# A change to a kernel

A Trainium2 kernel in raw Bass. Each change is traced through the code before it is run; then its result is given, and at the end why.

## The inputs

From the reference program:

~~~python
kernel_name = 'mk_early_fusion_embed_d1_tok_img768_r4_2b1ecd'
~~~

The reference program's inputs, by name, type and shape:

~~~text
x: float32 [64, 3, 224, 224]
x_txt: int32 [64, 32]
L0_tok_ln_gamma: float32 [3840]
L0_tok_ln_beta: float32 [3840]
L0_tok_W: float32 [3840, 192]
L0_tok_b: float32 [192]
L0_txt_tok_table: float32 [50257, 192]
L0_txt_pos_table: float32 [16, 192]
L0_txt_carry_W: float32 [192, 192]
L0_attn_Wqkv_w: float32 [576, 192]
L0_attn_Wqkv_b: float32 [576]
L0_attn_Wproj_w: float32 [192, 192]
L0_attn_Wproj_b: float32 [192]
L0_ffn_w1: float32 [768, 192]
L0_ffn_g1: float32 [192]
L0_ffn_w2: float32 [192, 768]
L0_ffn_g2: float32 [768]
~~~

## The kernel

This version passes the check below. Parts that the changes do not touch are left out, as marked.

~~~python
from contextlib import ExitStack
import concourse.bass as bass
from concourse import mybir
F32 = mybir.dt.float32
BF16 = mybir.dt.bfloat16
F16 = mybir.dt.float16
I32 = mybir.dt.int32
ALU = mybir.AluOpType
ACT = mybir.ActivationFunctionType
AX_X = mybir.AxisListType.X
IMAGES, CH, SIDE, PATCH = 64, 3, 224, 16
GRID = SIDE // PATCH
IMG_TOK, TXT_TOK, DIM = GRID * GRID, 32, 192
TOK = IMG_TOK + TXT_TOK
SHIFTS = 5
PATCH_DIM = PATCH * PATCH * SHIFTS * CH
HEADS, HD = 12, 16
HIDDEN = 4 * DIM
BASE = 16
ROWS_A = 8
TA = ROWS_A * GRID
TBI = IMG_TOK - TA
TB = TOK - TA
HALF = DIM // 2
GROUPS, PER = 3, 4
OFFS = PATCH // 2 + 1
LO, HI = CH * (PATCH + 2), 64 + CH * (PATCH + 2)
SK = TOK + TB
NCH = HIDDEN // 128
MAGIC16 = 1536.0
# ... lines 31 to 45 stand in the diff
    with ctx:
        def sb(name, shape, dt=F32):
            return ctx.enter_context(nc.sbuf_tensor(name, shape, dt))
        def sem(name):
            return ctx.enter_context(nc.semaphore(name))
# ... lines 51 to 59 left out
        ident = consts[:, 0:128]
        mult, mult_root = consts[:, 256:256 + OFFS], consts[:, 256 + OFFS:256 + MULT]
# ... lines 62 to 69 stand in the diff
        front_st = sb("front_st", [128, 16])
        ln_st = sb("ln_st", [128, 32])
        tok_t = sb("tok_t", [128, 2, DIM])
        xn = sb("xn", [128, 2, DIM])
        xnT = sb("xnT", [128, 2, TOK])
        wq_pad = sb("wq_pad", [128, 2, GROUPS, 128])
# ... lines 76 to 90 stand in the diff
        w2t = sb("w2t", [128, NCH, DIM], F16)
        isw = sb("isw", [128, 10])
        colsum = sb("colsum", [128, 3])
        idx = sb("idx", [128, IMAGES * TXT_TOK // 128], I32)
# ... lines 95 to 127 left out
        gel = part(probs_f, 0, 4 * HIDDEN).rearrange("p (b t d) -> p b t d", b=2, t=2)
# ... lines 129 to 131 left out
        q1 = part(xpix[0][:, :], 768, DIM).bitcast(F16).rearrange("p (t d) -> p t d", t=2)
        q1T = part(xpix[0][:, :], 960, 2 * TB).bitcast(F16).rearrange("p (t c k) -> p t c k", t=2, c=2)
        q2T = part(xpix[0][:, :], 1192, NCH * TB).bitcast(F16).rearrange("p (t c k) -> p t c k", t=2, c=NCH)
        v2 = part(xpix[1][:, :], 0, 4 * HIDDEN).rearrange("p (b t d) -> p b t d", b=2, t=2)
# ... lines 136 to 144 stand in the diff
        s_setw = sem("setup_weights_loaded")
        s_gam = sem("gamma_loaded")
# ... lines 147 to 166 left out
        s_statrd = sem("patch_stats_read")
        s_front = sem("patch_products_ready")
        s_tokrd = sem("patch_products_read")
# ... lines 170 to 176 left out
        s_xts = sem("normalised_transposed_copied")
        s_qp = sem("queries_ready")
        s_vp = sem("values_ready")
# ... lines 180 to 187 stand in the diff
        s_mt = sem("maxima_transposed")
        s_aux = sem("mask_and_maxima_copied")
        s_s2 = sem("scores_ready")
        s_p = sem("probabilities_ready")
        s_o = sem("attended_ready")
        s_oc = sem("attended_copied")
        s_at = sem("attended_normalised")
        s_z = sem("projection_ready")
        s_h2 = sem("attention_added")
# ... lines 197 to 205 left out
        f_v2 = sem("gelu_weighted")
# ... lines 207 to 212 left out
        f_vc = sem("vector_chain_ffn")
        s_apart = {eng: sem(f"waits_apart_{name}") for eng, name in ((nc.vector, "vector"), (nc.gpsimd, "pool"))}
# ... lines 215 to 227 stand in the diff
        def apart(eng):
            eng.sem_inc(s_apart[eng], 1)
# ... lines 230 to 232 left out
        def _(sp):
            sp.dma_start(consts[:, :], cf).then_inc(s_const, 16)
            sp.dma_start(cb_f, cb).then_inc(s_const, 16)
# ... lines 236 to 270 left out
            for c in range(2):
                rows = slice(c * HALF, (c + 1) * HALF)
                sp.dma_start(smallw[0:HALF, c, :], carry[rows, :]).then_inc(s_setw, 16)
                sp.dma_start(smallw[0:HALF, 2 + c, :], qkv_w[rows, :]).then_inc(s_setw, 16)
                sp.dma_start(smallw[0:HALF, 4 + c, :], proj_w[rows, :]).then_inc(s_setw, 16)
                sp.dma_start(w2n[0:HALF, c * HIDDEN:(c + 1) * HIDDEN], w2[rows, :]).then_inc(s_ffw, 16)
            sp.dma_start(rowb[0:1, 0:DIM], tok_b.rearrange("(a d) -> a d", a=1)).then_inc(s_setw, 16)
            sp.dma_start(posn[0:BASE, :], pos).then_inc(s_setw, 16)
            sp.dma_start(g1_b[:, :], g1.partition_broadcast(128)).then_inc(s_setw, 16)
            sp.dma_start(g2_b[:, :], g2.partition_broadcast(128)).then_inc(s_setw, 16)
            sp.wait_ge(s_zero, 5)
            sp.dma_start(bias_q[HALF:HALF + 1, :], qkv_b[0:DIM].rearrange("(a d) -> a d", a=1)).then_inc(s_setw, 16)
            for g in range(GROUPS):
                lo = PER * HD * g
                sp.dma_start(wq_pad[HALF:HALF + 1, 0, g, :].rearrange("p (j d) -> p j d", j=PER)[:, :, 0:HD],
                             qkv_b[lo:lo + PER * HD].rearrange("(a j d) -> a j d", a=1, j=PER)).then_inc(s_setw, 16)
# ... lines 287 to 290 left out
            def load_pixels(n, par):
                buf = xpix[par][:, :].rearrange("p (h w) -> p h w", h=GRID)
                rows = x[bass.ds(n, 1)].rearrange("a c (h i) w -> (a c) i h w", i=PATCH)
                for first, col in ((0, 0), (64, 1)):
                    for c in range(CH):
                        sp.dma_start(buf[first + PATCH * c:first + PATCH * (c + 1), :, 0:SIDE - col],
                                     rows[c][:, :, col:]).then_inc(s_x[par], 16)
                    sp.dma_start(buf[first + 48:first + 51, 1:GRID, 0:SIDE - col],
                                 rows[:, PATCH - 1, 0:GRID - 1, col:]).then_inc(s_x[par], 16)
                    sp.dma_start(buf[first + 51:first + 54, 0:GRID - 1, 0:SIDE - col],
                                 rows[:, 0, 1:GRID, col:]).then_inc(s_x[par], 16)
            sp.wait_ge(s_pad, 3)
            load_pixels(0, 0)
            sp.wait_ge(s_vset, V_SETUP)
            for k in range(4):
                dst = h_all[TBI:TB, :].rearrange("p (g k t d) -> p g k t d", k=4, t=2, d=DIM)[:, :, k, 1, :]
                sp.dma_start(dst, gath[32 * k:32 * k + 32, :, :]).then_inc(s_text, 16)
            sp.wait_ge(s_pad, 4)
            load_pixels(1, 1)
            def next_pixels(m, par):
# ... lines 311 to 330 stand in the diff
                    sp.dma_start(out[bass.ds(n, 1), lo:hi, :].rearrange("a t d -> (a t) d"),
                                 y[0:hi - lo, tile, :]).then_inc(f_out, 16)
            sp.wait_ge(f_out, 32 * IMAGES)
# ... lines 334 to 336 left out
        def _(pool):
# ... lines 338 to 346 left out
            def sides(m, par, count):
                pool.wait_ge(s_x[par], 16 * XDMA * count)
                edge = [t.rearrange("p (h w) -> p h w", h=GRID) for t in (side[par][:, :], xpix[par][:, :])]
                src = edge[1][:, :, PATCH - 1:SIDE - 1:PATCH]
                after(pool, s_lrstd, m)
                apart(pool)
                nc.gpsimd.tensor_copy(edge[0][0:LO, :, 1:GRID], src[0:LO]).then_inc(s_side, 1)
                pool.wait_ge(s_side, 2 * m + 1)
                apart(pool)
                nc.gpsimd.tensor_copy(edge[0][64:HI, :, 0:GRID - 1], src[64:HI]).then_inc(s_side, 1)
                pool.wait_ge(s_side, 2 * m + 2)
            def add_squares(m):
                pool.wait_ge(s_sq, m + 1)
                after(pool, s_stat, m)
                for k, (out_, a, b) in enumerate(((xsq[0:HI, 0:4, :], xsq[0:HI, 0:4, :], xsq[0:HI, 4:8, :]),
                                                  (xsq[0:HI, 0:2, :], xsq[0:HI, 0:2, :], xsq[0:HI, 2:4, :]),
                                                  (xsq[0:HI, 0, :], xsq[0:HI, 0, :], xsq[0:HI, 1, :]),
                                                  (ssq_sb[0:HI, :], xsq[0:HI, 0, :], xsq[0:HI, 8, :]))):
                    nc.gpsimd.tensor_tensor(out_, a, b, ALU.add).then_inc(s_ssq, 1)
                    pool.wait_ge(s_ssq, 4 * m + k + 1)
            def roots(m):
                pool.wait_ge(s_fvar, m + 1)
                nc.gpsimd.tensor_tensor(front_st[:, 8:10], front_st[:, 6:8], expo[:, 0:2],
                                        ALU.pow).then_inc(s_frstd, 1)
                pool.wait_ge(s_lvar, m + 1)
                nc.gpsimd.tensor_tensor(ln_st[:, 18:20], ln_st[:, 16:18], expo[:, 0:2],
                                        ALU.pow).then_inc(s_lrstd, 1)
            pool.wait_ge(s_pad, 3)
            pool.wait_ge(s_gath, 16 * N_G)
            sides(0, 0, 1)
            pool.wait_ge(s_tset, T_SETUP)
# ... lines 378 to 395 stand in the diff
                    nc.gpsimd.tensor_tensor(ff_st[:, b, 20:24], ff_st[:, b, 16:20], expo[:, 0:4],
                                            ALU.pow).then_inc(f_r1, 1)
                if not (isinstance(i, int) and (i < 0 or i >= IMAGES)):
                    after(pool, f_q2, i - 1)
                    for tile, P in enumerate((TA, TB)):
                        pool.wait_ge(f_g, 2 * i + tile + 1)
                        if tile == 0:
# ... lines 403 to 410 stand in the diff
            ffn_step(1, 1)
            ffn_step(2, 0)
            ffn_step(3, 1)
            with pool.Fori(2, PAIRS - 1) as t:
# ... lines 415 to 420 left out
        def _(dve):
            V = nc.vector
            steps = [0]
            def step(ins):
                steps[0] += 1
                ins.then_inc(s_vset, 1)
                dve.wait_ge(s_vset, steps[0])
# ... lines 428 to 434 left out
            step(V.memset(gel_sum[:, :, :], 1.0))
            step(V.memset(xnT[HALF:HALF + 1, :, :], 1.0))
# ... lines 437 to 442 stand in the diff
            step(V.tensor_copy(ident_h[:, :], ident))
            step(V.tensor_copy(w_eff[:, :, DIM:DIM + 1], mult.unsqueeze(2)))
# ... lines 445 to 532 left out
            links = [0, None]
            def link(ins):
                links[0] += 1
                ins.then_inc(s_vc, 1)
                dve.wait_ge(s_vc, links[1] + links[0])
            def front(m, between=None):
# ... lines 539 to 545 left out
                last.then_inc(s_statrd, 1)
                dve.wait_ge(s_statrd, m + 1)
# ... lines 548 to 553 left out
                last.then_inc(s_tokrd, 1)
                dve.wait_ge(s_tokrd, m + 1)
# ... lines 556 to 568 left out
                V.tensor_scalar(ln_st[:, 16:18], ln_st[:, 13:16:2], EPS_LN, None, ALU.add).then_inc(s_lvar, 1)
# ... lines 570 to 572 left out
                after(dve, s_xt, m)
                for tile, P in enumerate((TA, TB)):
                    last = V.tensor_scalar(xn[0:P, tile, :], h_all[0:P, hcols(m, tile)],
                                           ln_st[0:P, 12 + 2 * tile:13 + 2 * tile],
# ... lines 577 to 638 stand in the diff
                flinks[0] += 1
                ins.then_inc(f_vc, 1)
                dve.wait_ge(f_vc, flinks[1] + flinks[0])
            def ffn_step(i, b, new=True, mid=True, last_=True, skipped=0):
# ... lines 643 to 673 left out
                if last_:
# ... lines 675 to 677 left out
                    for tile, P in enumerate((TA, TB)):
                        end = V.scalar_tensor_tensor(y[0:P, tile, :], ps[0:P, 1, tile * 256:tile * 256 + DIM],
# ... lines 680 to 687 left out
                if new or mid:
# ... lines 689 to 694 left out
                    V.scalar_tensor_tensor(st[:, 36:40], st[:, 32:36], 127.0, st[:, 20:24],
                                           ALU.mult, ALU.mult).then_inc(f_sc, 1)
# ... lines 697 to 704 left out
            dve.wait_ge(s_h2, IMAGES)
# ... lines 706 to 719 left out
        def _(act):
            A = nc.scalar.activation
            def edge_squares(m, par, count):
                act.wait_ge(s_x[par], 16 * XDMA * count)
                after(act, s_ssq, 4 * m)
                act.wait_ge(s_side, 2 * (m + 1))
                pixels = xpix[par][0:HI, :].rearrange("p (t m e) -> p e m t", m=8, e=2)[:, 0]
                for o in (0, 7):
                    A(xsq[0:HI, o, :], pixels[:, o, :], ACT.Square, scale=mult_root[0:HI, o:o + 1])
                A(xsq[0:HI, 8, :], side[par][0:HI, :], ACT.Square, scale=mult_root[0:HI, 8:9])
# ... lines 730 to 783 stand in the diff
                act.wait_ge(s_wsrc[s], 16 * W_LOADS[s])
                for j in range(PATCH):
                    last = A(wraw[s][0:CH * PATCH, j, :], wraw[s][0:CH * PATCH, j, :], ACT.Copy,
# ... lines 787 to 790 left out
            spare = ps[:, 1:4, :].rearrange("p b k -> p (b k)")
            A(spare[:, 0:NCH * DIM], w1n, ACT.Abs, accum_out=colsum[:, 0:1]).then_inc(s_abs, 1)
            act.wait_ge(s_abs, 1)
            A(spare[0:HALF, 0:2 * HIDDEN], w2n[0:HALF], ACT.Abs, accum_out=colsum[0:HALF, 1:2]).then_inc(s_abs, 1)
# ... lines 795 to 809 stand in the diff
                    act.wait_ge(f_sc, i + 2)
                    after(act, f_t2, i - 1)
                ins = A(q2[0:P, tile, :], v2[0:P, 1 - b, tile, :], ACT.Copy, bias=MAGIC16,
# ... lines 813 to 815 left out
            def ffn_step(i, b, new=True, mid=True):
                m, j = i + 1, i - 1
                if new:
                    act.wait_ge(f_t1, m + 1)
                    after(act, f_m1, 2 * m)
                    for tile, P in enumerate((TA, TB)):
                        src = bank16(0, 4 * TB, F16).rearrange("p (t c k) -> p t c k", t=2, c=2)
# ... lines 823 to 834 left out
                if mid:
                    act.wait_ge(f_t2, j + 1)
                    after(act, f_m2, j)
                    for tile, P in enumerate((TA, TB)):
                        src = bank16(6 + tile, NCH * TB, F16).rearrange("p (c k) -> p c k", c=NCH)
# ... lines 840 to 847 left out
            act.wait_ge(s_h2, IMAGES)
# ... lines 849 to 860 left out
        def _(pe):
            MM, TR = nc.tensor.matmul, nc.tensor.transpose
            def patches(m, par, count, first, end):
                if first == 0:
                    pe.wait_ge(s_x[par], 16 * XDMA * count)
                    pe.wait_ge(s_side, 2 * (m + 1))
                    after(pe, s_tokrd, m)
                for i in range(first, end):
                    tile, o = i // OFFS, i % OFFS
                    lo, P = ((0, TA), (TA, TBI))[tile]
                    if o < 8:
                        src = xpix[par][0:HI, :].rearrange("p (t k) -> p t k", k=PATCH)[:, lo:lo + P, 2 * o]
                    else:
                        src = side[par][0:HI, lo:lo + P]
                    last = MM(ps_tok[tile][0:P, :], src, w_eff[0:HI, o, :], start=(o == 0), stop=(o == OFFS - 1))
                if end == 2 * OFFS:
                    last.then_inc(s_front, 1)
# ... lines 878 to 890 left out
            for g in range(GROUPS):
                for r in range(2):
                    lo = (g % 2) * DIM + r * HALF
# ... lines 894 to 897 left out
            pe.wait_ge(s_vset, READY2)
            for c in range(2):
                dst = bank16(6 + c, HIDDEN, F16)
# ... lines 901 to 904 left out
            pe.wait_ge(s_vset, READY2 + 8)
            for k in range(NCH):
                dst = bank16(6 + k // 3, 3 * DIM, F16)
                for r in range(2):
                    lo = (k % 3) * DIM + r * HALF
# ... lines 910 to 912 left out
            pe.wait_ge(s_vset, READY2 + 1)
# ... lines 914 to 916 left out
            pe.wait_ge(s_vset, READY2 + 6)
            for c in range(2):
                MM(ps[:, 4, 0:DIM], posTr[0:HALF, c, :], carryT[0:HALF, c, :], start=(c == 0), stop=False)
            MM(ps[:, 4, 0:DIM], rev, posn[0:BASE, :], start=False, stop=True).then_inc(s_tset, 1)
            pe.wait_ge(s_vset, READY2 + 12)
            MM(ps[:, 5, 0:DIM], ones[0:1, :], rowb[0:1, 0:DIM], start=True, stop=True).then_inc(s_tset, 1)
            pe.wait_ge(s_vset, V_SETUP)
            def square_turn(m):
                pe.wait_ge(s_ssq, 4 * (m + 1))
                for tile, (lo, P) in enumerate(((0, TA), (TA, TBI))):
                    last = MM(ps_stat[0:P, tile:tile + 1], ssq_sb[0:HI, lo:lo + P], ones[0:HI, 0:1],
                              start=True, stop=True)
# ... lines 929 to 1013 stand in the diff
            def project(n):
# ... lines 1015 to 1076 stand in the diff
                dst = bank16(0, 4 * TB, F16).rearrange("p (t c k) -> p t c k", t=2, c=2)
                for tile, P in enumerate((TA, TB)):
                    for c in range(2):
                        last = TR(dst[0:HALF, tile, c, 0:P], q1[0:P, tile, c * HALF:(c + 1) * HALF],
# ... lines 1081 to 1093 left out
            def turn_second(n):
                pe.wait_ge(f_q2, n + 1)
                after(pe, f_t2s, n)
                for tile, P in enumerate((TA, TB)):
                    dst = bank16(6 + tile, NCH * TB, F16).rearrange("p (c k) -> p c k", c=NCH)
# ... lines 1099 to 1118 left out
            pe.wait_ge(s_h2, IMAGES)
# ... lines 1120 to 1131 left out
def shape_constants():
# ... lines 1133 to 1138 left out
    count = np.zeros((LO, 18), np.float32)
# ... lines 1140 to 1146 left out
    mult = np.zeros((128, OFFS), np.float32)
    mult[0:LO, 0:8] = count[:, 1:17:2]
    mult[64:HI, 0:8] = count[:, 2:17:2]
    mult[0:LO, 8], mult[64:HI, 8] = count[:, 0], count[:, 17]
    assert (mult[:, 1:7] == mult[:, 1:2]).all()
    cf[:, 256:256 + MULT] = np.concatenate([mult, np.sqrt(mult)], axis=1)
# ... lines 1153 to 1167 stand in the diff
        'L0_attn_Wproj_b', 'L0_ffn_w1', 'L0_ffn_g1', 'L0_ffn_w2', 'L0_ffn_g2']
def kernel(**inputs):
    import numpy as np
# ... lines 1171 to 1180 left out
        args.append(nc.dram_tensor(name, a.shape, F32, kind="ExternalInput").ap())
# ... lines 1182 to 1185 left out
~~~

## The check

Each version is built for the chip and then run in the instruction-level simulator with its race detector on. The run must end, and the outputs must be finite and agree with the reference within bounds. A version can fail by a data race, a semaphore race, a deadlock, NaN or inf, wrong values, a read of memory that it has not written, or a refusal by the build. The simulator fills memory that was never written with NaN and refuses most reads of bytes that still belong to an earlier tile.

## Change 1, to the kernel above

~~~diff
--- before.py
+++ after.py
@@ -31,15 +31,17 @@
 MAGIC32 = 12582912.0
 NEG = -4.0e10
 EPS_LN, EPS_RMS = 1e-5, 1e-6
-READY1, READY2 = 35, 51
+READY1, READY2 = 36, 52
 N_W = HIDDEN * DIM
 MULT = 2 * OFFS
 C_F32 = 128 + 128 + MULT + 128 + 1
-STEP = 2
-STEPS = HEADS // STEP
+PAIR = 2
+STEPS = HEADS // PAIR
 Q_SPAN = 32768.0
-C_AUX = HEADS * TB
-C_MASK = C_AUX + 3 * 128
+C_SEL = GROUPS * TB
+C_MASK = C_SEL + TB
+DENS = GROUPS * TOK
+SPREAD = 18
 def build(nc, x, x_txt, gamma, beta, tok_w, tok_b, table, pos, carry, qkv_w, qkv_b,
           proj_w, proj_b, w1, g1, w2, g2, cf, cb, out):
     ctx = ExitStack()
@@ -62,8 +64,9 @@
         rev = consts[0:BASE, 256 + MULT:384 + MULT]
         low_rows = consts[:, 384 + MULT:C_F32]
         maskc = sb("maskc", [128, C_MASK], BF16)
-        aux_w = maskc[:, 0:C_AUX].rearrange("p (h k) -> p h k", h=HEADS)
-        mrows = maskc[:, C_AUX:C_MASK].rearrange("p (t k) -> p t k", t=3)
+        sel = maskc[:, 0:C_SEL].rearrange("p (g k) -> p g k", g=GROUPS)
+        tri = maskc[:, C_SEL:C_MASK]
+        nmax = sb("nmax", [128, 2, 128], BF16)
         ident_b = sb("ident_b", [128, 128], BF16)
         ident_h = sb("ident_h", [128, 128], F16)
         ones = sb("ones", [128, 128])
@@ -76,15 +79,18 @@
         bias_q = sb("bias_q", [128, DIM])
         fold = sb("fold", [128, PER * HD], F16)
         wp_pad = sb("wp_pad", [128, GROUPS, DIM])
-        q_hi = sb("q_hi", [128, GROUPS, TOK], F16)
-        q_lo = sb("q_lo", [128, GROUPS, TOK], F16)
-        q_mix = sb("q_mix", [128, GROUPS, TOK], F16)
+        q_hi = [sb(f"q_hi{i}", [128, GROUPS, TOK], F16) for i in range(2)]
+        q_lo = [sb(f"q_lo{i}", [128, GROUPS, TOK], F16) for i in range(2)]
+        q_mix = [sb(f"q_mix{i}", [128, GROUPS, TOK], F16) for i in range(2)]
         vaug = sb("vaug", [128, 2, HEADS, 32])
         aux = sb("aux", [128, SK], BF16)
         probs = sb("probs", [128, GROUPS, PER, SK])
         o_sb = sb("o_sb", [128, GROUPS, TOK])
         rden = sb("rden", [128, GROUPS, TOK])
         aT = sb("aT", [128, GROUPS, TOK])
+        den = sb("den", [PER * SPREAD, DENS // SPREAD])
+        den_inv = sb("den_inv", [PER * SPREAD, DENS // SPREAD])
+        den_rows = nc.dram_tensor("den_rows", (PER * SPREAD, DENS // SPREAD), F32, kind="Internal").ap()
         g1_b = sb("g1_b", [128, DIM])
         g2_b = sb("g2_b", [128, HIDDEN])
         w1t = sb("w1t", [128, 2, HIDDEN], F16)
@@ -136,9 +142,9 @@
         gsq = xsq[:, :, :].rearrange("p o t -> p (o t)")[:, 0:2 * HIDDEN].rearrange("p (t d) -> p t d", t=2)
         ps = ctx.enter_context(nc.psum_tensor("ps", [128, 8, 512], F32))
         ps_tok = [ps[:, 0, 0:DIM + 1], ps[:, 0, 256:256 + DIM + 1]]
-        ps_stat = ps[:, 1, IMG_TOK:IMG_TOK + 2]
-        ps_q = ps[:, 4:6, :].rearrange("p b (s k) -> p (b s) k", s=2)[:, 0:GROUPS, 0:TOK]
-        ps_o = [ps[:, 3, 0:TOK], ps[:, 0, 0:TOK], ps[:, 1, 256:256 + TOK]]
+        ps_stat = ps[:, 0, 200:202]
+        ps_q = ps[:, 2:4, :].rearrange("p b (s k) -> p (b s) k", s=2)[:, 0:GROUPS, 0:TOK]
+        ps_o = ps_q
         def bank16(b, n, dt):
             return ps[:, b, 0:n // 2].bitcast(dt)
         s_const = sem("constants_loaded")
@@ -180,8 +186,10 @@
         s_q = sem("queries_high_ready")
         s_mix = sem("queries_mixed")
         s_lo = sem("queries_low_ready")
+        s_den = sem("denominators_spread")
         s_rc = sem("denominators_inverted")
-        s_sh = sem("denominators_moved")
+        s_row = sem("inverses_stored")
+        s_sh = sem("inverses_broadcast")
         s_v = sem("values_copied")
         s_s1 = sem("max_scores_ready")
         s_mx = sem("maxima_ready")
@@ -215,13 +223,13 @@
         block = ctx.enter_context(nc.Block())
         PAIRS = IMAGES // 2
         XDMA = 10
-        S1R = 6
-        MXK = S1R + 1
+        MXR = 3
+        OCS = 2
         V_FRONT = 5
         COLSUM = 11
-        V_SETUP, T_SETUP = 68, 9
+        V_SETUP, T_SETUP = 69, 9
         W_LOADS = [3, 3, 3, 6, 6]
-        S1_ROUNDS = [(0, 2, 0, 3), (0, 0, 0, 3), (1, 2, 0, 2), (1, 0, 0, 2), (1, 2, 2, 3), (1, 0, 2, 3)]
+        S1_ROUNDS = [(0, 0, 3), (1, 0, 2), (1, 2, 3)]
         def after(eng, s, value):
             if not (isinstance(value, int) and value <= 0):
                 eng.wait_ge(s, value)
@@ -311,20 +319,37 @@
                 sp.wait_ge(s_front, m + 1)
                 sp.wait_ge(s_sq, m + 1)
                 load_pixels(m + 2, par)
-            def move_inverses(n):
-                for k, groups in enumerate((slice(0, 2), slice(2, 3))):
-                    sp.wait_ge(s_rc, GROUPS * n + k + 2)
-                    for j in range(PER):
-                        sp.dma_start(rden[32 * j:32 * j + HD, groups, :],
-                                     rden[32 * j + HD:32 * j + 2 * HD, groups, :]).then_inc(s_sh, 16)
+            def turn_denominators(n):
+                sp.wait_ge(s_oc, OCS * (n + 1))
+                for j in range(PER):
+                    row = 32 * j + HD
+                    sp.dma_start(den[SPREAD * j:SPREAD * (j + 1), :],
+                                 o_sb[row:row + 1, :, :].rearrange("p g k -> p (g k)")
+                                 .rearrange("p (s k) -> p s k", s=SPREAD)).then_inc(s_den, 16)
+                sp.wait_ge(s_rc, n + 1)
+                sp.dma_start(den_rows, den_inv[:, :]).then_inc(s_row, 16)
+                sp.wait_ge(s_row, 16 * (n + 1))
+                after(sp, s_at, n)
+                for j in range(PER):
+                    src = den_rows[SPREAD * j:SPREAD * (j + 1), :].rearrange("s k -> (s k)")
+                    sp.dma_start(rden[32 * j:32 * j + 32, :, :].rearrange("p g k -> p (g k)"),
+                                 src.partition_broadcast(32)).then_inc(s_sh, 16)
             next_pixels(0, 0)
             next_pixels(1, 1)
-            with sp.Fori(0, PAIRS - 2) as t:
+            next_pixels(2, 0)
+            def step_images(n, par, old=True, load=True):
+                if old:
+                    turn_denominators(n)
+                if load:
+                    next_pixels(n + 3, par)
+            step_images(0, 1)
+            step_images(1, 0)
+            with sp.Fori(1, PAIRS - 3) as t:
                 for par in range(2):
-                    move_inverses(2 * t + par)
-                    next_pixels(2 * t + par + 2, par)
-            for n in range(IMAGES - 4, IMAGES):
-                move_inverses(n)
+                    step_images(2 * t + par, 1 - par)
+            step_images(IMAGES - 6, 1)
+            for n in range(IMAGES - 5, IMAGES):
+                step_images(n, None, load=False)
             with sp.Fori(0, IMAGES) as n:
                 sp.wait_ge(f_y, n + 1)
                 for tile, (lo, hi) in enumerate(((0, TA), (TA, TOK))):
@@ -378,18 +403,22 @@
             nc.gpsimd.memset(xpix[1][:, :], 0.0).then_inc(s_pad, 1)
             pool.wait_ge(s_pad, 4)
             add_squares(0)
-            roots(0)
-            sides(1, 1, 1)
-            add_squares(1)
-            def pair(t):
+            def step_images(n, par, count, newer=True, newest=True):
+                if newer:
+                    roots(n + 2)
+                if newest:
+                    sides(n + 3, par, count)
+                    add_squares(n + 3)
+            step_images(-2, 1, 1)
+            step_images(-1, 0, 2)
+            step_images(0, 1, 2)
+            step_images(1, 0, 3)
+            with pool.Fori(1, PAIRS - 2) as t:
                 for par in range(2):
-                    roots(2 * t + par + 1)
-                    sides(2 * t + par + 2, par, t + 2)
-                    add_squares(2 * t + par + 2)
-            pair(0)
-            with pool.Fori(1, PAIRS - 1) as t:
-                pair(t)
-            roots(IMAGES - 1)
+                    step_images(2 * t + par, 1 - par, t + 2 + par)
+            step_images(IMAGES - 4, 1, PAIRS)
+            step_images(IMAGES - 3, 0, None, newest=False)
+            step_images(IMAGES - 2, 1, None, newest=False)
             def ffn_step(i, b, new=True, mid=True):
                 if new or mid:
                     pool.wait_ge(f_var, i + 2)
@@ -403,8 +432,11 @@
                             pool.wait_ge(f_r1, i + 2)
                         else:
                             pool.wait_ge(f_v2, 2 * i + 1)
-                        nc.gpsimd.tensor_tensor(v2[0:P, b, tile, :], gel[0:P, b, tile, :], g2_b[0:P, :],
-                                                ALU.mult).then_inc(f_v2, 1)
+                        for lo in range(0, HIDDEN, HIDDEN // 4):
+                            cols = slice(lo, lo + HIDDEN // 4)
+                            last = nc.gpsimd.tensor_tensor(v2[0:P, b, tile, cols], gel[0:P, b, tile, cols],
+                                                           g2_b[0:P, cols], ALU.mult)
+                        last.then_inc(f_v2, 1)
                     pool.wait_ge(f_v2, 2 * i + 2)
             ffn_step(-1, 1, mid=False)
             ffn_step(0, 0, mid=False)
@@ -437,6 +469,7 @@
             step(V.memset(vaug[:, :, :, :], 1.0))
             step(V.memset(colsum[:, :], 0.0))
             assert steps[0] == COLSUM
+            step(V.memset(nmax[:, :, :], 0.0))
             dve.wait_ge(s_const, 32)
             step(V.tensor_copy(maskc[:, :], cb_f))
             step(V.tensor_copy(ident_b[:, :], ident))
@@ -577,62 +610,66 @@
                                            ln_st[0:P, 18 + tile:19 + tile], ALU.subtract, ALU.mult)
                 last.then_inc(s_xn, 1)
                 assert links[0] == V_FRONT, links[0]
-            def split_queries(m):
+            def split_queries(m, b):
                 dve.wait_ge(s_q, m + 1)
-                V.scalar_tensor_tensor(q_mix[:, :, :], q_hi[:, :, :], low_rows, ps_q, ALU.mult,
+                V.scalar_tensor_tensor(q_mix[b][:, :, :], q_hi[b][:, :, :], low_rows, ps_q, ALU.mult,
                                        ALU.add).then_inc(s_mix, 1)
-                V.tensor_tensor(q_lo[:, :, :], ps_q, q_hi[:, :, :], ALU.subtract).then_inc(s_lo, 1)
-            def maxima(n, in_between):
-                neg = [mrows[0:TB, t, 116:128] for t in (0, 2)]
-                after(dve, s_mt, n)
-                for r, (t, j0, g0, g1) in enumerate(S1_ROUNDS):
-                    k = (TA, TOK)[t]
-                    dve.wait_ge(s_s1, S1R * n + r + 1)
-                    dst = neg[t].rearrange("p (g j) -> p j g", j=PER)[:, j0:j0 + 2, g0:g1]
-                    src = ps[0:TB, 4 + j0:6 + j0, 0:(g1 - g0) * k].rearrange("p b (g k) -> p b g k", k=k)
-                    V.tensor_reduce(dst, src, AX_X, ALU.max, negate=True).then_inc(s_mx, 1)
-                    if r == 2:
-                        in_between()
-                dve.wait_ge(s_mx, MXK * n + MXK - 1)
-                V.tensor_copy(mrows[0:TB, 1, 116:128], neg[1]).then_inc(s_mx, 1)
-            def invert(n, k):
-                dve.wait_ge(s_oc, GROUPS * n + k + 1)
-                V.reciprocal(rden[:, k, :], o_sb[:, k, :]).then_inc(s_rc, 1)
+                V.tensor_tensor(q_lo[b][:, :, :], ps_q, q_hi[b][:, :, :], ALU.subtract).then_inc(s_lo, 1)
+            def maxima(n, r):
+                t, g0, g1 = S1_ROUNDS[r]
+                k = (TA, TOK)[t]
+                if r == 0:
+                    after(dve, s_mt, n)
+                dve.wait_ge(s_s1, MXR * n + r + 1)
+                dst = nmax[0:TB, t, :].rearrange("p (j s) -> p j s", j=PER)[:, :, g0:g1]
+                src = ps[0:TB, 4:4 + PER, 0:(g1 - g0) * k].rearrange("p b (g k) -> p b g k", k=k)
+                V.tensor_reduce(dst, src, AX_X, ALU.max, negate=True).then_inc(s_mx, 1)
+            def invert(n):
+                dve.wait_ge(s_den, 16 * PER * (n + 1))
+                V.reciprocal(den_inv[:, :], den[:, :]).then_inc(s_rc, 1)
             def normalise(n):
-                dve.wait_ge(s_sh, 32 * PER * (n + 1))
+                dve.wait_ge(s_sh, 16 * PER * (n + 1))
                 after(dve, s_z, n)
                 V.tensor_tensor(aT[:, :, :], o_sb[:, :, :], rden[:, :, :], ALU.mult).then_inc(s_at, 1)
             def add_attention(n):
                 dve.wait_ge(s_z, n + 1)
                 for tile, P in enumerate((TA, TB)):
                     rows = h_all[0:P, hcols(n, tile)]
-                    last = V.tensor_tensor(rows, ps[0:P, 3, tile * 256:tile * 256 + DIM], rows, ALU.add)
+                    last = V.tensor_tensor(rows, ps[0:P, 1, tile * 256:tile * 256 + DIM], rows, ALU.add)
                 last.then_inc(s_h2, 1)
-            def step_images(n, old=True, new=True):
-                if new:
-                    links[:] = [0, (n + 1) * V_FRONT]
-                    front(n + 1)
+            def step_images(n, b, prev=True, old=True, new=True, newer=True):
+                def between():
+                    if prev:
+                        normalise(n - 1)
+                    if new:
+                        split_queries(n + 1, b)
+                if newer:
+                    links[:] = [0, (n + 2) * V_FRONT]
+                    front(n + 2, between)
+                else:
+                    between()
+                if prev:
+                    add_attention(n - 1)
+                if new:
+                    maxima(n + 1, 0)
+                    maxima(n + 1, 1)
                 if old:
-                    for k in range(GROUPS):
-                        invert(n, k)
-                if new:
-                    split_queries(n + 1)
-                    maxima(n + 1, lambda: old and normalise(n))
-                else:
-                    normalise(n)
-                if old:
-                    add_attention(n)
+                    invert(n)
+                if new:
+                    maxima(n + 1, 2)
             dve.wait_ge(s_text, 64)
-            step_images(-1, old=False)
-            step_images(0)
-            step_images(1)
-            def pair(t):
+            step_images(-2, 1, prev=False, old=False, new=False)
+            step_images(-1, 0, prev=False, old=False)
+            step_images(0, 1, prev=False)
+            step_images(1, 0)
+            with dve.Fori(1, PAIRS - 2) as t:
                 for par in range(2):
-                    step_images(2 * t + par)
-            with dve.Fori(1, PAIRS - 1) as t:
-                pair(t)
-            step_images(IMAGES - 2)
-            step_images(IMAGES - 1, new=False)
+                    step_images(2 * t + par, 1 - par)
+            step_images(IMAGES - 4, 1)
+            step_images(IMAGES - 3, 0)
+            step_images(IMAGES - 2, 1, newer=False)
+            step_images(IMAGES - 1, 0, new=False, newer=False)
+            step_images(IMAGES, 1, old=False, new=False, newer=False)
             F_LINKS = 6 + 1
             flinks = [0, None]
             def flink(ins):
@@ -730,54 +767,55 @@
             def inner_squares(m, par):
                 pixels = xpix[par][0:HI, :].rearrange("p (t m e) -> p e m t", m=8, e=2)[:, 0]
                 A(xsq[0:HI, 1:7, :], pixels[:, 1:7, :], ACT.Square, scale=mult_root[0:HI, 1:2]).then_inc(s_sq, 1)
-            def exps(n, first, end):
-                for k in range(first, end):
-                    act.wait_ge(s_s2, STEPS * n + k + 1)
-                    after(act, s_o, GROUPS * n)
-                    A(probs[0:TB, k // 2, 2 * (k % 2):2 * (k % 2) + 2, :],
-                      ps[0:TB, 4 + 2 * (k % 2):6 + 2 * (k % 2), 0:SK], ACT.Exp,
+            def exps(n, g):
+                act.wait_ge(s_s2, GROUPS * n + g + 1)
+                after(act, s_o, GROUPS * n)
+                for e in range(2):
+                    A(probs[0:TB, g, 2 * e:2 * e + 2, :], ps[0:TB, 4 + 2 * e:6 + 2 * e, 0:SK], ACT.Exp,
                       scale=isw[0:TB, 7:8]).then_inc(s_p, 1)
             def copy_turned(m):
                 act.wait_ge(s_xt, m + 1)
                 after(act, s_qp, m)
-                A(xnT[0:HALF, :, :], ps[0:HALF, 2, 0:2 * TOK].rearrange("p (c k) -> p c k", c=2),
+                A(xnT[0:HALF, :, :], ps[0:HALF, 1, 0:2 * TOK].rearrange("p (c k) -> p c k", c=2),
                   ACT.Copy).then_inc(s_xts, 1)
-            def copy_attended(n, k):
-                act.wait_ge(s_o, GROUPS * n + k + 1)
+            def copy_attended(n, lo, hi):
+                act.wait_ge(s_o, GROUPS * n + hi)
                 after(act, s_at, n)
-                A(o_sb[:, k, :], ps_o[k], ACT.Copy).then_inc(s_oc, 1)
-            def high_queries(m):
+                A(o_sb[:, lo:hi, :], ps_o[:, lo:hi, :], ACT.Copy).then_inc(s_oc, 1)
+            def high_queries(m, b):
                 act.wait_ge(s_qp, m + 1)
-                after(act, s_s2, STEPS * m)
-                A(q_hi[:, :, :], ps_q, ACT.Copy).then_inc(s_q, 1)
+                A(q_hi[b][:, :, :], ps_q, ACT.Copy).then_inc(s_q, 1)
             def copy_values(m):
                 act.wait_ge(s_vp, m + 1)
                 after(act, s_o, GROUPS * m)
                 A(vaug[0:TB, :, :, 0:HD],
-                  ps[0:TB, 2, :].rearrange("p (t d) -> p t d", t=2)[:, :, 0:DIM]
+                  ps[0:TB, 1, :].rearrange("p (t d) -> p t d", t=2)[:, :, 0:DIM]
                   .rearrange("p t (h d) -> p t h d", d=HD), ACT.Copy, scale=isw[0:TB, 8:9]).then_inc(s_v, 1)
             def copy_maxima(m):
                 act.wait_ge(s_mt, m + 1)
-                after(act, s_s2, STEPS * m)
-                A(aux[:, :], bank16(2, SK, BF16), ACT.Copy).then_inc(s_aux, 1)
-            def step_images(n, par, count, old=True, new=True, newest=True):
+                after(act, s_s2, GROUPS * m)
+                A(aux[:, :], bank16(1, SK, BF16), ACT.Copy).then_inc(s_aux, 1)
+            def step_images(n, b, par, count, old=True, new=True, newer=True, newest=True):
                 if old:
-                    exps(n, 0, 4)
-                    copy_attended(n, 0)
-                    exps(n, 4, STEPS)
-                if new:
-                    copy_turned(n + 1)
+                    exps(n, 0)
+                if new:
+                    high_queries(n + 1, b)
                 if old:
-                    copy_attended(n, 1)
-                    copy_attended(n, 2)
+                    exps(n, 1)
+                    exps(n, 2)
+                if newer:
+                    copy_turned(n + 2)
+                if old:
+                    copy_attended(n, 0, 2)
                 if newest:
-                    edge_squares(n + 2, par, count)
-                if new:
-                    high_queries(n + 1)
+                    edge_squares(n + 3, par, count)
+                if old:
+                    copy_attended(n, 2, 3)
+                if new:
+                    copy_values(n + 1)
                 if newest:
-                    inner_squares(n + 2, par)
-                if new:
-                    copy_values(n + 1)
+                    inner_squares(n + 3, par)
+                if new:
                     copy_maxima(n + 1)
             act.wait_ge(s_gam, 16 * N_GAM)
             for s in (1, 2):
@@ -795,15 +833,17 @@
             act.wait_ge(s_vset, V_SETUP)
             edge_squares(0, 0, 1)
             inner_squares(0, 0)
-            step_images(-1, 1, 1, old=False)
-            def pair(t):
+            step_images(-2, 1, 1, 1, old=False, new=False)
+            step_images(-1, 0, 0, 2, old=False)
+            step_images(0, 1, 1, 2)
+            step_images(1, 0, 0, 3)
+            with act.Fori(1, PAIRS - 2) as t:
                 for par in range(2):
-                    step_images(2 * t + par, par, t + 2)
-            pair(0)
-            with act.Fori(1, PAIRS - 1) as t:
-                pair(t)
-            step_images(IMAGES - 2, 0, None, newest=False)
-            step_images(IMAGES - 1, 1, None, new=False, newest=False)
+                    step_images(2 * t + par, 1 - par, 1 - par, t + 2 + par)
+            step_images(IMAGES - 4, 1, 1, PAIRS)
+            step_images(IMAGES - 3, 0, 0, None, newest=False)
+            step_images(IMAGES - 2, 1, 1, None, newer=False, newest=False)
+            step_images(IMAGES - 1, 0, 0, None, new=False, newer=False, newest=False)
             def quantise(i, b, tile):
                 P = (TA, TB)[tile]
                 if tile == 0:
@@ -929,85 +969,88 @@
                 last.then_inc(s_stat, 1)
             def turn(n):
                 pe.wait_ge(s_xn, n + 1)
-                after(pe, s_aux, n)
+                after(pe, s_h2, n - 2)
                 for c in range(2):
                     for tile, P in enumerate((TA, TB)):
                         lo = c * TOK + tile * TA
-                        last = TR(ps[0:HALF, 2, lo:lo + P], xn[0:P, tile, c * HALF:(c + 1) * HALF], ident[0:P, 0:P])
+                        last = TR(ps[0:HALF, 1, lo:lo + P], xn[0:P, tile, c * HALF:(c + 1) * HALF], ident[0:P, 0:P])
                 last.then_inc(s_xt, 1)
             def queries(n):
                 pe.wait_ge(s_xts, n + 1)
-                after(pe, s_p, STEPS * n - 1)
+                after(pe, s_oc, OCS * (n - 1))
                 for g in range(GROUPS):
                     for c in range(2):
                         K = HALF + 1 - c
                         last = MM(ps_q[:, g, :], wq_pad[0:K, c, g, :],
                                   xnT[0:K, c, :], start=(c == 0), stop=(c == 1))
                 last.then_inc(s_qp, 1)
-            def token_values(n):
+            def token_values(n, b, newer):
                 pe.wait_ge(s_mix, n + 1)
+                if newer:
+                    pe.wait_ge(s_xts, n + 2)
+                else:
+                    pe.wait_ge(s_h2, n - 1)
                 for tile, lo in enumerate((0, TA)):
                     for g in range(GROUPS):
                         at = tile * 256 + g * PER * HD
-                        last = MM(ps[0:TB, 2, at:at + PER * HD], q_mix[:, g, lo:lo + TB], fold[:, :],
+                        last = MM(ps[0:TB, 1, at:at + PER * HD], q_mix[b][:, g, lo:lo + TB], fold[:, :],
                                   start=True, stop=True)
                 last.then_inc(s_vp, 1)
-            def score_round(n, r):
-                t, j0, g0, g1 = S1_ROUNDS[r]
+            def score_round(n, b, r):
+                t, g0, g1 = S1_ROUNDS[r]
                 if r == 0:
                     pe.wait_ge(s_mix, n + 1)
                     after(pe, s_p, STEPS * n)
-                elif r == 1:
-                    pe.wait_ge(s_lo, n + 1)
                 else:
-                    pe.wait_ge(s_mx, MXK * n + r - 1)
+                    pe.wait_ge(s_mx, MXR * n + r)
                 lo, hi, k, first = (0, TB, TA, 0) if t == 0 else (TA, TOK, TOK, TA)
-                tri = mrows[0:TB, 2 * t, 0:k - first].unsqueeze(1).to_broadcast([TB, g1 - g0, k - first])
-                out_ = [ps[0:TB, 4 + j0 + e, 0:(g1 - g0) * k].rearrange("p (g k) -> p g k", k=k) for e in range(2)]
-                for e in range(2):
-                    MM(out_[e][:, :, first:], ident_b[0:TB, 0:TB], tri, start=True, stop=False,
+                ahead = tri[0:TB, 0:k - first].unsqueeze(1).to_broadcast([TB, g1 - g0, k - first])
+                out_ = [ps[0:TB, 4 + j, 0:(g1 - g0) * k].rearrange("p (g k) -> p g k", k=k) for j in range(PER)]
+                for j in range(PER):
+                    MM(out_[j][:, :, first:], ident_b[0:TB, 0:TB], ahead, start=True, stop=False,
                        skip_group_check=True)
                 for g in range(g0, g1):
-                    for e in range(2):
-                        rows = slice(32 * (j0 + e), 32 * (j0 + e) + 32)
-                        last = MM(out_[e][:, g - g0, :], q_mix[rows, g, lo:hi], q_hi[rows, g, 0:k],
+                    for j in range(PER):
+                        rows = slice(32 * j, 32 * j + 32)
+                        last = MM(out_[j][:, g - g0, :], q_mix[b][rows, g, lo:hi], q_hi[b][rows, g, 0:k],
                                   start=False, stop=True, skip_group_check=True)
                 last.then_inc(s_s1, 1)
             def turn_maxima(n):
-                pe.wait_ge(s_mx, MXK * n + MXK)
+                pe.wait_ge(s_mx, MXR * (n + 1))
                 pe.wait_ge(s_v, n + 1)
-                dst = bank16(2, SK, BF16)
-                for k, (lo, P) in enumerate(((0, TA), (TA, TB), (TOK, TB))):
-                    last = TR(dst[:, lo:lo + P], mrows[0:P, k, :], ident_b[0:P, 0:P])
+                dst = bank16(1, SK, BF16)
+                for lo, P, t in ((0, TA, 0), (TA, TB, 1), (TOK, TB, 1)):
+                    last = TR(dst[:, lo:lo + P], nmax[0:P, t, :], ident_b[0:P, 0:P])
                 last.then_inc(s_mt, 1)
-            def scores(n, k):
-                if k == 0:
+            def scores(n, b, g):
+                if g == 0:
                     pe.wait_ge(s_aux, n + 1)
-                elif k > 1:
-                    pe.wait_ge(s_p, STEPS * n + k - 1)
-                g, j0 = k // 2, STEP * (k % 2)
-                for e in range(STEP):
-                    MM(ps[0:TB, 4 + j0 + e, 0:SK], aux_w[:, PER * g + j0 + e, :], aux[:, :], start=True, stop=False,
+                    pe.wait_ge(s_lo, n + 1)
+                else:
+                    pe.wait_ge(s_p, STEPS * n + 2 * g)
+                for j in range(PER):
+                    both = ps[0:TB, 4 + j, 0:2 * TOK].rearrange("p (a k) -> p a k", a=2)[:, :, 0:TB]
+                    MM(both, tri[0:TB, 0:TB], ident_b[0:TB, 0:TB].unsqueeze(1).to_broadcast([TB, 2, TB]),
+                       start=True, stop=False, skip_group_check=True)
+                for j in range(PER):
+                    rows = slice(32 * j, 32 * j + 32)
+                    MM(ps[0:TB, 4 + j, 0:SK], sel[rows, g, :], aux[rows, :], start=False, stop=False,
                        skip_group_check=True)
                 for lo, hi, at in ((0, TOK, 0), (TA, TOK, TOK)):
-                    for part_ in (q_hi, q_lo):
-                        for e in range(STEP):
-                            rows = slice(32 * (j0 + e), 32 * (j0 + e) + 32)
-                            last = MM(ps[0:TB, 4 + j0 + e, at:at + hi - lo], part_[rows, g, lo:lo + TB],
-                                      q_mix[rows, g, lo:hi], start=False, stop=(part_ is q_lo and lo > 0),
+                    for part_ in (q_hi[b], q_lo[b]):
+                        for j in range(PER):
+                            rows = slice(32 * j, 32 * j + 32)
+                            last = MM(ps[0:TB, 4 + j, at:at + hi - lo], part_[rows, g, lo:lo + TB],
+                                      q_mix[b][rows, g, lo:hi], start=False, stop=(part_ is q_lo[b] and lo > 0),
                                       skip_group_check=True)
                 last.then_inc(s_s2, 1)
             def values(n, g, new):
                 pe.wait_ge(s_p, STEPS * n + 2 * g + 2)
-                if g == 0:
-                    after(pe, s_h2, n)
-                if g == 1 and new:
-                    pe.wait_ge(s_tokrd, n + 2)
-                if g == 2 and new:
-                    pe.wait_ge(s_statrd, n + 2)
+                if g == 0 and new:
+                    pe.wait_ge(s_lo, n + 2)
                 for tile, (lo, K, at, end) in enumerate(((0, TA, 0, TOK), (TA, TB, TOK, SK))):
                     for j in range(PER):
-                        last = MM(ps_o[g][32 * j:32 * j + 32, lo:TOK], vaug[0:K, tile, PER * g + j, :],
+                        last = MM(ps_o[32 * j:32 * j + 32, g, lo:TOK], vaug[0:K, tile, PER * g + j, :],
                                   probs[0:K, g, j, at:end], start=(tile == 0), stop=(tile == 1),
                                   skip_group_check=True)
                 last.then_inc(s_o, 1)
@@ -1015,62 +1058,58 @@
                 pe.wait_ge(s_at, n + 1)
                 for tile, (lo, P) in enumerate(((0, TA), (TA, TB))):
                     for g in range(GROUPS):
-                        last = MM(ps[0:P, 3, tile * 256:tile * 256 + DIM], aT[:, g, lo:lo + P], wp_pad[:, g, :],
+                        last = MM(ps[0:P, 1, tile * 256:tile * 256 + DIM], aT[:, g, lo:lo + P], wp_pad[:, g, :],
                                   start=(g == 0), stop=(g == GROUPS - 1))
                 last.then_inc(s_z, 1)
-            P1, P2, P3, P4 = 11, 13, 14, 17
-            def step_images(n, par, count, old=True, new=True, newest=True):
+            P1, P2, P3, P4 = 4, 8, 12, 16
+            def step_images(n, b, par, count, prev=True, old=True, new=True, newer=True, newest=True):
+                def part_of_patches(first, end):
+                    if newest:
+                        patches(n + 3, par, count, first, end)
                 if old:
-                    for k in range(STEPS):
-                        scores(n, k)
-                        if k == 3:
-                            values(n, 0, new)
-                if new:
-                    turn(n + 1)
+                    scores(n, 1 - b, 0)
+                if newer:
+                    square_turn(n + 2)
+                if new:
+                    queries(n + 1)
                 if old:
+                    scores(n, 1 - b, 1)
+                if prev:
+                    project(n - 1)
+                if old:
+                    scores(n, 1 - b, 2)
+                    values(n, 0, new)
                     values(n, 1, new)
+                if newer:
+                    turn(n + 2)
+                part_of_patches(0, P1)
+                if old:
                     values(n, 2, new)
                 if new:
-                    queries(n + 1)
-                if newest:
-                    if old:
-                        pe.wait_ge(s_oc, GROUPS * n + 2)
-                    patches(n + 2, par, count, 0, P1)
-                if new:
-                    score_round(n + 1, 0)
-                    token_values(n + 1)
-                    score_round(n + 1, 1)
-                if newest:
-                    patches(n + 2, par, count, P1, P2)
-                if new:
-                    score_round(n + 1, 2)
-                if newest:
-                    patches(n + 2, par, count, P2, P3)
-                if new:
-                    score_round(n + 1, 3)
-                if old:
-                    project(n)
-                if new:
-                    score_round(n + 1, 4)
-                    score_round(n + 1, 5)
-                if newest:
-                    patches(n + 2, par, count, P3, P4)
+                    token_values(n + 1, b, newer)
+                    score_round(n + 1, b, 0)
+                part_of_patches(P1, P2)
+                if new:
+                    score_round(n + 1, b, 1)
+                part_of_patches(P2, P3)
+                if new:
+                    score_round(n + 1, b, 2)
+                part_of_patches(P3, P4)
                 if new:
                     turn_maxima(n + 1)
-                if newest:
-                    patches(n + 2, par, count, P4, 2 * OFFS)
-                    square_turn(n + 2)
-            square_turn(0)
-            step_images(-1, 1, 1, old=False)
-            step_images(0, 0, 2)
-            step_images(1, 1, 2)
-            def pair(t):
+                part_of_patches(P4, 2 * OFFS)
+            step_images(-2, 1, 1, 1, prev=False, old=False, new=False)
+            step_images(-1, 0, 0, 2, prev=False, old=False)
+            step_images(0, 1, 1, 2, prev=False)
+            step_images(1, 0, 0, 3)
+            with pe.Fori(1, PAIRS - 2) as t:
                 for par in range(2):
-                    step_images(2 * t + par, par, t + 2)
-            with pe.Fori(1, PAIRS - 1) as t:
-                pair(t)
-            step_images(IMAGES - 2, 0, None, newest=False)
-            step_images(IMAGES - 1, 1, None, new=False, newest=False)
+                    step_images(2 * t + par, 1 - par, 1 - par, t + 2 + par)
+            step_images(IMAGES - 4, 1, 1, PAIRS)
+            step_images(IMAGES - 3, 0, 0, None, newest=False)
+            step_images(IMAGES - 2, 1, 1, None, newer=False, newest=False)
+            step_images(IMAGES - 1, 0, 0, None, new=False, newer=False, newest=False)
+            step_images(IMAGES, 1, 1, None, old=False, new=False, newer=False, newest=False)
             def turn_first(n):
                 pe.wait_ge(f_q1, n + 1)
                 after(pe, f_t1s, n)
@@ -1153,15 +1192,11 @@
     for r in range(128):
         cf[BASE - 1 - r % BASE, 256 + MULT + r] = 1
     cb = np.zeros((128, C_MASK), np.float32)
-    sel = cb[:, 0:C_AUX].reshape(128, HEADS, TB)
-    for h in range(HEADS):
-        sel[0:TB, h, :] = np.eye(TB)
-        sel[TB + h, h, :] = 1
-    masks = cb[:, C_AUX:].reshape(128, 3, 128)
+    sel = cb[:, 0:C_SEL].reshape(128, GROUPS, TB)
+    for g in range(GROUPS):
+        sel[g::32, g, :] = 1
     q = np.arange(TB)
-    ahead = np.where(q[None, :] > q[:, None], NEG, 0)
-    masks[0:TB, 0, 0:TB] = ahead
-    masks[0:TB, 2, 0:TB] = ahead
+    cb[0:TB, C_SEL:] = np.where(q[None, :] > q[:, None], NEG, 0)
     return cf, cb
 _INS = ['x', 'x_txt', 'L0_tok_ln_gamma', 'L0_tok_ln_beta', 'L0_tok_W', 'L0_tok_b', 'L0_txt_tok_table',
         'L0_txt_pos_table', 'L0_txt_carry_W', 'L0_attn_Wqkv_w', 'L0_attn_Wqkv_b', 'L0_attn_Wproj_w',
~~~

### Trace

1. Hunks in diff order.
 - Constants: READY1/READY2 and V_SETUP rise by one; PAIR, C_SEL, DENS=3·228=684 and SPREAD=18 are new.
 - `maskc` becomes `sel` plus `tri`; `nmax` is new.
 - q_hi/q_lo/q_mix become pairs; `den`, `den_inv` and DRAM `den_rows` are new.
 - PSUM: `ps_stat` moves to bank 0 columns 200:202, `ps_q` to banks 2-3, and `ps_o = ps_q`.
 - Semaphores s_den, s_row; MXR=3, OCS=2; three S1_ROUNDS.
 - SP: `turn_denominators` and a three-image lookahead.
 - Pool: `step_images` replaces `pair`; FFN multiply in four column pieces.
 - DVE, ACT, PE: step schedules one image deeper, indexed by buffer b.
 - Host: new `cb`.

2. Setup count. One `step(V.memset(nmax...))` is added after the COLSUM assertion, so later counts rise by one: 35→36, 51→52, 68→69. This agrees. nmax is fully zeroed before any transpose reads its unused columns.

3. Mask arithmetic. TA=112, TB=116, TOK=228, SK=344. In `score_round`, `ident_b` times `tri` gives NEG where key > query. In `scores`, `tri` is stationary and the identity moves, giving the transpose on columns 0:116 and 228:344; 228+116=344 fits SK. `sel[g::32, g, :] = 1` selects row 32j+g of `aux`, and `maxima` writes column 32j+g of nmax, which `turn_maxima` turns into that row. Each bank gets one start=True matmul, and later ones overwrite cleared columns or add, as the Trainium skill's PSUM page describes has_written. Round widths are 3·112=336, 2·228=456 and 1·228=228, all below 512. Closed.

4. Does bank 1 get overwritten before its reader? PE order in step n is project(n-1), turn(n+2), token_values(n+1), turn_maxima(n+1). Project follows scores(n,0), whose `pe.wait_ge(s_aux, n + 1)` covers the copy of the last maxima. turn(n+2) waits s_h2 ≥ n. token_values(n+1) waits s_xts ≥ n+3, or s_h2 ≥ n near the end. turn_maxima waits s_v. Closed.

5. Banks 2-3 hold queries, then attended values. queries(n+1) waits s_oc ≥ 2n, both copies of image n-1, and follows scores(n,0) with s_lo ≥ n+1. values(n,0) waits s_lo ≥ n+2 when another image follows, after DVE has read ps_q. copy_attended(n,0,2) reads bank 2 while values(n,2) may write bank 3, so no bank is shared. The last image already has s_lo ≥ 64 from scores. Closed.

6. Banks 4-7. score_round(n+1,0) waits s_p ≥ 6(n+1); rounds 1 and 2 wait s_mx ≥ 3(n+1)+r. scores(n,0) waits s_aux, which follows all three maxima, and g=1,2 wait s_p ≥ 6n+2g. Closed.

7. Doubled queries. For n=2, b=1 holds image 3. Its former user is image 1; high_queries(3) follows exps(2,0), which follows scores(2,0), issued after all of scores(1) on PE, where the PSUM page states that matmuls complete in program order. DVE writes q_mix after s_q. Closed.

8. Denominators. 684/18=38, so four rows of [18,38] fill den's 72 partitions. den is refilled only after the previous `s_rc` wait; den_inv is rewritten only after normalise waits s_sh, which follows s_row; rden waits s_at; den_rows is stored again only after s_rc of the next inversion, which follows the s_sh wait. Every DMA wait is for a full count: 64 for s_den, 16 for s_row, 64 for s_sh. The DMA source view is [1,18,38] against a destination of [18,38], equal in elements; the lines shown do not settle whether the builder compares ranks, so no fault is asserted.

9. Bank 0 shared by `ps_tok` and `ps_stat`. square_turn(n+2) in step n comes after patches(n+2) in step n-1, so its start=True interrupts no open sum. The first wait and reads of `front` are left out, so the exact DVE order is not decidable here. patches waits s_tokrd before refilling.

10. SP loads. next_pixels(0..2) load images 2, 3, 4; step_images(0,1) loads 5 into parity 1; loop t=1 gives n=2, image 7, parity 1. Last load is n=IMAGES-6=58, image 63. Fori excludes its end, as the old loop followed by IMAGES-2 shows: SP's loop ends at n=57. Turn_denominators(n) finishes its broadcasts before blocking on s_front, and DVE's invert(n) precedes maxima(n+1,2). No cycle there.

11. Which images does DVE's front process? `if newer: ... front(n + 2, between)`. Steps run from n=-2 (front(0)); loop t=1..29 covers n=2..59 (fronts 4..61); IMAGES-4 does front(62), IMAGES-3 does front(63). IMAGES-2 has `newer=False`. Total 64 calls, and each call increments s_lvar once, by the printed `.then_inc(s_lvar, 1)`. Final s_lvar is 64.

12. Which images does Pool's roots process? `if newer: roots(n + 2)`. n=-2 gives roots(0); the loop ends at n=59 with roots(61). Then `step_images(IMAGES - 4, 1, PAIRS)` gives roots(62) and sides(63, 1, 32), with the right parity and count. `step_images(IMAGES - 3, 0, None, newest=False)` gives roots(63). `step_images(IMAGES - 2, 1, None, newest=False)` leaves `newer=True`, so it gives roots(64).

13. Could roots(64) get through? It executes `pool.wait_ge(s_fvar, m + 1)` with m=64, hence 65, and later `pool.wait_ge(s_lvar, m + 1)`, also 65. The s_fvar increment stands in omitted front lines, but s_lvar alone decides it: 64 fronts leave it at 64 and nothing printed raises it elsewhere. ACT and PE give IMAGES-2 `newer=False`, agreeing with DVE. The old code ended with `roots(IMAGES - 1)`, so no 65th call existed. Pool stands here for ever.

14. Does the stall matter? Pool's `ffn_step(-1, 1, mid=False)` comes after this call in program order and issues the FFN's pow and the v2 multiply. The FFN then lacks f_r1 and f_v2, y is not produced, and SP stops at `sp.wait_ge(f_y, n + 1)`. The four-piece multiply itself is sound: 768/4=192 columns, with the increment on the last piece.

15. Weighing. The bank, buffer and DMA orders traced close on printed waits; the DMA rank and the hidden front lines remain possible but unshown faults. The 65th roots call is certain on every schedule: a wait for 65 against a count of 64. The forecast is a hang after the attention images, before any output row is stored.

Verdict before the run: it deadlocks (chance of passing: 2 in 100).

### Result

The version deadlocked.

~~~text
DeadlockException: Deadlock detected!
simulate(): machine quiescent with 49 timeline(s) still parked — deadlock:
  core 0 I-1654: parked on SemWait { wait: SyncWait { sync_type: semaphore, id: 161, ant_name: Some("inverse_roots_ready"), wait_mode: sem_ge_imm, wait_value: Some(1), wait_reg: None }, receive_overhead_ns: 7 }
  core 0 I-2458: parked on SemWait { wait: SyncWait { sync_type: semaphore, id: 163, ant_name: Some("first_transposed"), wait_mode: sem_ge_imm, wait_value: Some(1), wait_reg: None }, receive_overhead_ns: 8 }
[cut]
~~~

## Trying a fix

Steps 12 to 14 found it. Pool blocks in roots(64), so "inverse_roots_ready" and "first_transposed" are still awaited at 1: the FFN never starts. The repair must stop Pool at roots(63). DVE's `front` runs only 64 times, so deleting Pool's IMAGES-2 call matches the producers.

~~~diff
--- before.py
+++ after.py
@@ -419,5 +419,4 @@
             step_images(IMAGES - 4, 1, PAIRS)
             step_images(IMAGES - 3, 0, None, newest=False)
-            step_images(IMAGES - 2, 1, None, newest=False)
             def ffn_step(i, b, new=True, mid=True):
                 if new or mid:
~~~

Pool now makes roots calls 0 to 63 and sides calls 0 to 63, matching the 64 fronts and 64 pixel loads, and then enters its FFN. No buffer or count changes. The new risk is that the FFN has not run in this version: its four-piece multiply with one increment, its reused buffers and the final values are untested. The multiply looks sound on the printed lines, so a pass is likely. Chance of passing: 87 in 100.

The patched version passed the check.

The pass confirms that Pool's surplus call alone stopped the run, and that the FFN behind it, with the four-piece multiply, is clean under the check; the patched version was not run on a chip. The patch cures the fault and gives up nothing. The try's "the FFN never starts" is too strong: the wait for "inverse_roots_ready" is likely the FFN's own on `f_r1`, whose name stands in a left-out line, so the FFN stalls near its start.

## Why change 1 failed

The rule comes from the code's arithmetic: a wait above the highest count that its semaphore reaches never ends. Before the change, Pool's schedule closed with `roots(IMAGES - 1)`, so its last wait asked for exactly the 64 that the fronts supply. A chip would hang too (not run); the Trainium skill's page on debugging hangs lists an unsatisfiable semaphore wait as a cause.

The trace in hindsight. The verdict before the run was right, by the real cause; steps 11 to 13 decided it and recount correctly. Step 14 is false in one detail: it says `ffn_step(-1, 1, mid=False)` "issues the FFN's pow and the v2 multiply". With i = -1 the guard `(i < 0 or i >= IMAGES)` skips the multiply; the first comes in `ffn_step(0, 0, mid=False)`. The stall stands. Step 10 says that `turn_denominators(n)` "finishes its broadcasts before blocking on s_front"; the printed code only issues those DMAs, with no SP wait on s_sh, and since they complete without SP its finding of no cycle stands. Step 8's doubt over the DMA ranks and step 9's over the left-out front lines, both named in step 15 as possible faults, are settled for the checker: the patched version keeps those lines, builds and runs clean. Steps 9 and 13 touched left-out lines; 13 closed on the printed s_lvar.

To carry over. When a software pipeline is deepened and each engine gets its own peeled tail, count every engine's calls per semaphore to the last image and compare the flags of the tail calls; a default left on for one engine can add a wait that no producer meets.
